# A change to a kernel

A Trainium2 kernel in Tile for eight cores. Each change is traced through the code before it is run; then its result is given, and at the end why.

## The inputs

From the reference program:

~~~python
kernel_name = 'mk_adaln_d1_jaxref_r4_69b49a'
~~~

The reference program's inputs, by name, type and shape, before any split over the cores:

~~~text
L0_attn_out: bfloat16 [4, 2048, 256]
L0_attn_Ww: bfloat16 [256, 256]
L0_attn_Wr: bfloat16 [256, 256]
L0_attn_decay: bfloat16 [4]
L0_attn_log_alpha: bfloat16 [4]
L0_ffn_w1_w: bfloat16 [1024, 256]
L0_ffn_w1_s: bfloat16 [1024]
L0_ffn_w2_w: bfloat16 [1024, 256]
L0_ffn_w2_s: bfloat16 [1024]
L0_ffn_h1_w: bfloat16 [1024, 1024]
L0_ffn_h1_s: bfloat16 [1024]
L0_ffn_h2_w: bfloat16 [1024, 1024]
L0_ffn_h2_s: bfloat16 [1024]
L0_ffn_w3_w: bfloat16 [256, 1024]
L0_ffn_w3_s: bfloat16 [256]
L0_c: bfloat16 [4, 256]
L0_wmod: bfloat16 [256, 1536]
~~~

## The kernel

This version passes the check below. Parts that the changes do not touch are left out, as marked.

~~~python
import math
import numpy as np
import ml_dtypes
import concourse.bass as bass
from concourse import mybir
from concourse.libnrt import PhysicalAddress, get_dma_mask_from_physical, logical_to_physical_core_id
BF = mybir.dt.bfloat16
F32 = mybir.dt.float32
AF = mybir.ActivationFunctionType
ALU = mybir.AluOpType
ET = mybir.EngineType
ALL8 = [list(range(8))]
NB = 4
LEVELS = (2, 4, 8, 16, 32)
def input_shard_spec():
    ab, abh = ("core_a", "core_b"), ("core_a", "core_b", "hbm")
    return {
        "L0_attn_out": (ab, None, None),
# ... lines 19 to 25 left out
        "L0_c": (ab, None),
    }
def _target(arm, r):
    ph = logical_to_physical_core_id(arm.logical - arm.logical % 8 + r, arm.node_id_4)
    pa = PhysicalAddress.from_phys(ph, node_id=arm.node_id_4)
    return dict(pid=pa.pnc, routing_id=pa.rid, dma_engine_mask=get_dma_mask_from_physical(arm.pa.phys, ph))
def _consts():
# ... lines 33 to 35 left out
    def add(name, a):
        a = np.broadcast_to(a, (128, a.shape[1])).astype(np.float32)
        off[name] = (sum(c.shape[1] for c in cols), a.shape[1])
        cols.append(a)
    add("ident", np.eye(128))
    add("hsel", (np.arange(128)[:, None] // 64 == np.arange(2)[None, :]))
    add("gt", 63.0 - p)
    add("pad", np.zeros((128, 1)))
    add("diffU", np.maximum(i - p, 0))
    add("diffL", np.maximum(p - i, 0))
    add("iota", i + 0 * p)
    add("U0", (i > p))
    add("L0", (i < p))
    add("I64", (i == p))
    add("m2L", 1.0 * (i == p) - 1.0 * ((i == p - 1) & (p % 2 == 1)))
    for s in LEVELS:
        c2 = np.array([q for q in range(64) if q % (2 * s) >= s])[None, :]
        add(f"mq{s}", -1.0 * ((c2 // (2 * s) == p // (2 * s)) & (p % (2 * s) < s)) + 1.0 * (c2 == p))
        if s < 32:
            add(f"ic{s}", 1.0 * ((i == p) & (i % (2 * s) < s)))
    return np.concatenate(cols, 1).astype(ml_dtypes.bfloat16), off
def kernel(tc, ins, outs):
# ... lines 58 to 62 left out
    V, A, P, T, SP = nc.vector, nc.scalar, nc.gpsimd, nc.tensor, nc.sync
    cnp, coff = _consts()
    cdram = nc.inline_tensor(cnp, name="ktab")
    with ExitStack() as es:
        sb = es.enter_context(tc.sbuf_pool(name="sb", bufs=1))
        wk = es.enter_context(tc.sbuf_pool(name="wk", bufs=2))
        psp = es.enter_context(tc.psum_pool(name="ps", bufs=7))
        pss = es.enter_context(tc.psum_pool(name="pss", bufs=1))
        def ps_f(shape):
            n = int(np.prod(shape[1:]))
            t = psp.tile([128, 512], F32, name="mm", tag="mm")
            return _v(t[:, 0:n], shape)
        def ps_b(shape):
            n = int(np.prod(shape[1:]))
            t = psp.tile([128, 1024], BF, name="mmb", tag="mm")
            return _v(t[:, 0:n], shape)
# ... lines 79 to 84 left out
        ct = sb.tile([128, cnp.shape[1]], BF, name="ct")
        cT = sb.tile([128, 2], BF, name="cT")
        xb = sb.tile([128, 16, 256], BF, name="xb")
        xo = sb.tile([128, 8, 256], BF, name="xo")
        wm = sb.tile([128, 2, 1536], BF, name="wm")
        Wwn = sb.tile([128, 256], BF, name="Wwn")
        Wrn = sb.tile([128, 2, 256], BF, name="Wrn")
        decb = sb.tile([128, 1], BF, name="decb")
        lab = sb.tile([128, 2], BF, name="lab")
        scb = sb.tile([128, 6], BF, name="scb")
        wAn = sb.tile([128, 512], BF, name="wAn")
        wh1n = sb.tile([128, 1024], BF, name="wh1n")
        wh2n = sb.tile([128, 1024], BF, name="wh2n")
        w3n = sb.tile([128, 2, 128], BF, name="w3n")
        xv = x_d.rearrange("(t p) c -> p t c", p=128)
        A.dma_start(out=cT[:], in_=g("c")[0].rearrange("(k p) -> p k", p=128))
        for h in range(2):
            A.dma_start(out=decb[h * 64:(h + 1) * 64, :], in_=g("attn_decay")[h:h + 1].partition_broadcast(64))
        A.dma_start(out=ct[:], in_=cdram[:, :])
# ... lines 104 to 110 left out
        SP.dma_start(out=wm[:, :, 0:512], in_=wmv[:, :, 0:512])
# ... lines 112 to 114 left out
        SP.dma_start(out=wAn[:, 0:256], in_=g("ffn_w1_w")[:, :])
        SP.dma_start(out=wAn[:, 256:512], in_=g("ffn_w2_w")[:, :])
        for j, nm in enumerate(("w1", "w2", "h1", "h2")):
            P.dma_start(out=scb[:, j:j + 1], in_=g(f"ffn_{nm}_s").rearrange("(p o) -> p o", o=1))
        P.dma_start(out=scb[:, 4:6], in_=g("ffn_w3_s").rearrange("(o p) -> p o", p=128))
        SP.dma_start(out=wh1n[:], in_=g("ffn_h1_w")[:, :])
        ldx(8, 16)
        SP.dma_start(out=wh2n[:], in_=g("ffn_h2_w")[:, :])
        SP.dma_start(out=w3n[:], in_=g("ffn_w3_w").rearrange("(o p) i -> p o i", p=128))
        SP.dma_start(out=wm[:, :, 512:1536], in_=wmv[:, :, 512:1536])
        SP.dma_start(out=Wrn[:], in_=g("attn_Wr").rearrange("(o p) i -> p o i", p=128))
        for h in range(2):
            SP.dma_start(out=lab[h * 64:(h + 1) * 64, :],
                         in_=g("attn_log_alpha").rearrange("(g h) -> h g", h=2)[h:h + 1, :].partition_broadcast(64)
                         .rearrange("b o g -> b (o g)"))
        xov = x_d.rearrange("(k q t p) c -> k q p t c", k=NB, q=2, t=2, p=128)
        for k in range(NB):
            SP.dma_start(out=xo[:, 2 * k:2 * k + 2, :],
                         in_=xov[k, bass.ds(hp_s, 1)].rearrange("q p t c -> (q p) t c"))
        def C(name):
            o, n = coff[name]
            return ct[:, o:o + n]
        ident = C("ident")
        es.enter_context(tc.manual_schedule(engines={ET.Pool, ET.PE, ET.DVE, ET.Activation}))
        hp_v = V.partition_id() % 2
        def S_(name, shape, dt=BF):
            return sb.tile(shape, dt, name=name)
        one_t = S_("one_t", [128, 1], F32)
        mh = S_("mh", [128, 8], F32)
        cf = S_("cf", [128, 2], F32)
        ce = S_("ce", [128, 2], F32)
        schl = S_("schl", [128, 2, 2])
        dec = S_("dec", [128, 4], F32)
        vec = S_("vec", [128, 2, 2], F32)
        vecn = S_("vecn", [128, 2, 2], F32)
        vec2 = S_("vec2", [128, 4], F32)
        mU = S_("mU", [128, 64], F32)
        mL = S_("mL", [128, 64], F32)
        gpT = S_("gpT", [128, 64])
        gtail = S_("gtail", [128, 2], F32)
        gCI = S_("gCI", [128, 64])
        WwT = S_("WwT", [128, 2, 128])
        rkx = S_("rkx", [128, 2049])
        tab = [S_(f"tab{k}", [128, 8, 128]) for k in range(NB)]
        Qb = [{s: S_(f"Q{s}_{k}", [128, 8, 64]) for s in LEVELS[:-1]} for k in range(2)]
        S0 = S_("S0", [128, 64])
        gat = [S_(f"gat{k}", [128, 2, 256]) for k in range(NB)]
        wA_all = S_("wA_all", [128, 8, 4, 128])
        h1_all = S_("h1_all", [128, 8, 8, 128])
        h2_all = S_("h2_all", [128, 8, 8, 128])
        w3_all = S_("w3_all", [128, 8, 256])
        obd = [nc.dram_tensor(f"obd{k}", [8, 2, 128, 256], BF) for k in range(NB - 1)]
        obuf = S_("obuf", [128, 8, 2, 256])
        st_all = S_("st_all", [128, 16, 6], F32)
        mv_all = S_("mv_all", [128, 16, 2], F32)
        rstd_all = S_("rstd_all", [128, 16], F32)
        scB = S_("scB", [128, 2, 2, 128])
        A1 = S_("A1", [128, 256])
        A0 = S_("A0", [128, 256])
        gbB = S_("gbB", [128, 256])
        mvo = S_("mvo", [128, 8, 2], F32)
        rso = S_("rso", [128, 8], F32)
        xr = S_("xr", [128, 8, 256])
        x2 = S_("x2", [128, 8, 256], F32)
        WrT = S_("WrT", [128, 2, 256])
        alf = S_("alf", [128, 2], F32)
        scf = S_("scf", [128, 6], F32)
        w3g = S_("w3g", [128, 8, 256])
        h2T = S_("h2T", [128, 2, 1024])
        st2 = S_("st2", [128, 8, 6], F32)
        mv2 = S_("mv2", [128, 8, 2], F32)
        rs2 = S_("rs2", [128, 8], F32)
        WV = [S_(f"WV{k}", [128, 8, 128]) for k in range(NB)]
        cc = es.enter_context(tc.collective(
            replica_groups=ALL8, sems=12,
            shared_outs=[wA_all[:], h1_all[:], h2_all[:], w3_all[:]] + [t[:] for t in gat] + [t.ap() for t in obd] + [obuf[:]]))
        sems = cc.sems
        cols2 = lambda ap, s: ap.rearrange("p (b two s) -> p b two s", two=2, s=s)[:, :, 1, :]
        cols1 = lambda ap, s: ap.rearrange("p (b two s) -> p b two s", two=2, s=s)[:, :, 0, :]
        half = lambda t, s, j: t[:].rearrange("p c (b two s) -> p c b two s", two=2, s=s)[:, :, :, j, :]
        pk = lambda ap, s: ap.rearrange("p (b s) -> p b s", s=s)
        pk8 = lambda ap, s: ap.rearrange("p c (b s) -> p c b s", s=s)
        H = [slice(0, 64), slice(64, 128)]
        CH = [(c, h) for c in range(8) for h in H]
        bc8 = lambda ap, n: ap.unsqueeze(1).to_broadcast([128, 8, n])
        rsq = lambda o, n: P.tensor_tensor(out=o, in0=o, in1=mh[:, 0:n], op=ALU.pow)
        ts = lambda o, i, s1, op0, s2=None, op1=None: V.tensor_scalar(
            out=o, in0=i, scalar1=s1, scalar2=s2, op0=op0, **({"op1": op1} if op1 is not None else {}))
# ... lines 203 to 397 stand in the diff
                starts.append(state["S"])
                for h in H:
# ... lines 400 to 422 stand in the diff
                i = i0 + t
                T.matmul(pw_[:, t, :], lhsT=ident, rhs=xo[:, i, :], start=True, stop=False)
                T.matmul(pw_[:, t, :], lhsT=ident, rhs=xr[:, i, :], start=False, stop=False)
# ... lines 426 to 571 stand in the diff
                    cc.remote_dma(obuf[:, r, :, :].rearrange("p t c -> p (t c)"), ot[:].rearrange("p t c -> p (t c)"),
                                  remote_sem=sems[8 + k], **_target(arm, 0))
                else:
                    cc.remote_dma(obd[k].ap()[r].rearrange("t p c -> p t c"), ot[:],
                                  remote_sem=sems[8 + k], **_target(arm, 0))
                if r == 0:
                    ob = obuf[:] if k == NB - 1 else obd[k].ap()
                    cc.wait_inc(sems[8 + k], 4 * 16 + 4 * 8, acquire=[ob])
                    for rr in range(8):
                        o0 = 512 * k + 256 * (rr % 2)
                        if k == NB - 1:
                            SP.dma_start(out=out[rr // 2, o0:o0 + 256, :].rearrange("(t p) c -> p t c", p=128),
# ... lines 584 to 631 stand in the diff
~~~

## The check

Each version is built for the chip and then run in the instruction-level simulator with its race detector on. The run must end, and the outputs must be finite and agree with the reference within bounds. A version can fail by a data race, a semaphore race, a deadlock, NaN or inf, wrong values, a read of memory that it has not written, or a refusal by the build. The simulator fills memory that was never written with NaN and refuses most reads of bytes that still belong to an earlier tile. Tile gives a tile its slot at its first write; tiles of one tag take their slots in the order in which the code first writes them, while other ready work may be reordered; a deadlock over slots is found when the kernel is built. The race detector takes semaphore waits and drains, with what follows from them, as order. Queue order serves between TensorE's matmuls and transposes, except in the row-tile case below; on another engine it does not order a compute instruction's write after an earlier compute instruction's read, whatever the distance. It also counts as data races, when nothing orders them, two engines on one PSUM bank and 32-partition quadrant, reads included; two matmuls from different row tiles of one tiling mode into one bank and quadrant; and two Pool instructions in which different Q7 cores both read or both write the same 16 partitions, the cores being counted from each operand's start partition. A wait on an engine's compute instruction covers its earlier compute instructions. Most reads of SBUF or PSUM bytes last written under another tensor's name are refused, padding included.

## Change 1, to the kernel above

~~~diff
--- before.py
+++ after.py
@@ -203,195 +203,230 @@
         tt = lambda o, a, b, op: V.tensor_tensor(out=o, in0=a, in1=b, op=op)
         MUL, ADD, SUB = ALU.mult, ALU.add, ALU.subtract
         state = {"S": S0[:]}
+        PP = 0.27
+        def y(eng, cost, needs=(), gives=None, acq=(), rel=(), par=False):
+            return eng, cost, needs, gives, acq, rel, par
         def th_setup():
-            yield [("V", .2), ("A", 1.5)], ["c"], None
+            yield y("V", .3, ["c"])
             V.memset(one_t[:], 1.0)
             V.memset(mh[:], -0.5)
             V.memset(rkx[:, 0:1], 0.0)
             V.memset(S0[:], 0.0)
             ts(dec[:, 0:1], decb[:], -1.0, MUL)
             tt(dec[:, 1:2], dec[:, 0:1], decb[:], ALU.min)
+            yield y("A", 1.5, [], "csilu")
             A.activation(ce[:], cT[:], AF.Exp, scale=-1.0)
             A.activation(dec[:, 1:2], dec[:, 1:2], AF.Exp)
-            yield [("A", 1.4), ("V", .1)], [], None
+            yield y("A", 1.4)
             A.activation(dec[:, 1:2], dec[:, 1:2], AF.Ln, bias=one_t[:])
+            yield y("V", .15)
             V.scalar_tensor_tensor(out=dec[:, 2:3], in0=decb[:], scalar=0.0, in1=dec[:, 1:2], op0=ALU.min, op1=SUB)
             ts(dec[:, 3:4], dec[:, 2:3], 64.0, MUL)
-            yield [("A", 2.3)], ["ct"], "exps"
+            yield y("A", 2.3, ["ct"])
             lng = dec[:, 2:3]
             A.activation(gtail[:, 0:1], C("gt"), AF.Exp, scale=lng)
             A.activation(gtail[:, 1:2], dec[:, 3:4], AF.Exp)
             A.activation(mL[:], C("diffL"), AF.Exp, scale=lng)
             A.activation(mU[:], C("diffU"), AF.Exp, scale=lng)
             A.activation(gpT[:], C("iota"), AF.Exp, scale=lng)
-            yield [("V", .5)], [], "tabs"
+            yield y("V", .5, [], "tabs")
             tt(mL[:], mL[:], C("L0"), MUL)
             tt(mU[:], mU[:], C("U0"), MUL)
             ts(gCI[:], C("I64"), gtail[:, 1:2], MUL)
-            yield [("A", .1)], ["lab"], "alf"
+            yield y("A", .1, ["lab"], "alf")
             A.activation(alf[:], lab[:], AF.Exp)
         def th_mod():
-            yield [("V", .5)], ["csilu"], None
+            yield y("V", .5, ["csilu"])
             ts(ce[:], ce[:], 1.0, ADD)
             V.reciprocal(ce[:], ce[:])
             tt(cf[:], cT[:], ce[:], MUL)
             V.tensor_copy(schl[:, :, 0], cf[:])
             tt(schl[:, :, 1], cf[:], schl[:, :, 0], SUB)
-            yield [("PE", .3), ("V", .4)], ["wm"], "vec"
+            yield y("PE", .3, ["wm"], acq=["mm"])
             pv = ps_f([128, 4, 2])
             for j in range(4):
                 for k in range(2):
                     T.matmul(pv[:, j, :], lhsT=wm[:, k, j * 128:(j + 1) * 128], rhs=schl[:, k, :], start=k == 0, stop=k == 1)
+            yield y("V", .4, [], "vec", rel=["mm"])
             V.tensor_reduce(out=vecn[:].rearrange("p m h -> p (m h)"), in_=pv, axis=mybir.AxisListType.X, op=ADD)
             ts(vecn[:, 1, :], vecn[:, 1, :], 1.0, ADD)
             V.tensor_copy(vec[:, :, 0:1], vecn[:, :, bass.ds(hp_v, 1)])
             V.tensor_copy(vec[:, :, 1:2], vecn[:, :, bass.ds(1 - hp_v, 1)])
-            yield [("PE", .15), ("V", .2)], ["Ww"], "WwT"
+            yield y("PE", .15, ["Ww"], acq=["mm"])
             pw = ps_b([128, 2, 128])
             for h in range(2):
                 T.transpose(pw[:, h, :], Wwn[:, h * 128:(h + 1) * 128], ident)
+            yield y("V", .2, [], "WwT", rel=["mm"])
             V.tensor_copy(WwT[:], pw)
         def th_q(k):
             for s in LEVELS[:-1]:
-                yield [("P", .55)], ["ct"], f"q{k}_{s}"
+                yield y("P", .55, ["ct"], f"q{k}_{s}")
                 P.tensor_copy(Qb[k][s][:], C(f"ic{s}").unsqueeze(1).to_broadcast([128, 8, 64]))
-        X_, ATT = {}, {}
+        def th_gc():
+            for k in range(NB):
+                yield y("P", .55, ["tabs"], f"gc{k}")
+                P.tensor_copy(tab[k][:, :, 64:128], bc8(gCI[:], 64))
+        ATT, PRE = {}, {}
         def th_prep(k):
             ts4 = range(4 * k, 4 * k + 4)
             rs = rstd_all[:, 4 * k:4 * k + 4]
             for t in ts4:
-                yield [("V", .35)], [f"x{k}"], None
+                yield y("V", .335, [f"x{k}"], par=t % 4 < 3)
                 V.bn_stats(st_all[:, t, :], xb[:, t, :])
-            yield [("V", .4)], [], None
+            yield y("V", .4)
             for t in ts4:
                 V.bn_aggr(mv_all[:, t, :], st_all[:, t, :])
             ts(rs, mv_all[:, 4 * k:4 * k + 4, 1], 1e-5, ADD)
-            yield [("P", 1.0)], [], None
+            yield y("P", 1.0)
             rsq(rs, 4)
-            yield [("V", 1.05), ("PE", .3)], [], None
+            yield y("V", 1.05, [], acq=["pre"])
             xh = wk.tile([128, 4, 256], BF, name="xh")
-            tp = ps_b([128, 2, 512])
             for t in range(4):
                 ts(xh[:, t, :], xb[:, 4 * k + t, :], mv_all[:, 4 * k + t, 0:1], SUB, rs[:, t:t + 1], MUL)
+            yield y("PE", .5, [], acq=["mm"])
+            tp = ps_b([128, 2, 512])
             for h in range(2):
                 for t in range(4):
                     T.transpose(tp[:, h, t * 128:(t + 1) * 128], xh[:, t, h * 128:(h + 1) * 128], ident)
-            yield [("V", .45), ("A", .55), ("PE", .1), ("V", .1)], ["vec"], None
+            yield y("V", .45, ["vec"], f"hT0_{k}")
             hT = wk.tile([128, 2, 512], BF, name="hT")
+            ts(hT[:, 0, :], tp[:, 0, :], vec[:, 1, 0:1], MUL, vec[:, 0, 0:1], ADD)
+            PRE[k] = (tp, hT)
+            yield y("A", .52)
             sq = wk.tile([128, 512], BF, name="sq")
-            ts(hT[:, 0, :], tp[:, 0, :], vec[:, 1, 0:1], MUL, vec[:, 0, 0:1], ADD)
             A.activation(sq[:], hT[:, 0, :], AF.Square)
+            yield y("PE", .15, [], acq=["mm"])
             pq = ps_f([128, 4, 2])
             for t in range(4):
                 T.matmul(pq[:, t, :], lhsT=sq[:, t * 128:(t + 1) * 128], rhs=C("hsel"), start=True, stop=True)
+            yield y("V", .08, rel=["mm"])
             iv = wk.tile([128, 8], F32, name="iv")
             ivh = wk.tile([128, 8], BF, name="ivh")
             ts(iv[:], pq.rearrange("p a b -> p (a b)"), 1e-24, ALU.max)
-            yield [("P", 1.65)], [], f"iv{k}"
+            yield y("P", 1.62)
             P.tensor_tensor(out=ivh[:], in0=iv[:], in1=mh[:], op=ALU.pow)
-            yield [("A", .7)], [], None
+            yield y("A", .52)
+            ivb = wk.tile([128, 8, 64], BF, name="ivb")
+            A.copy(ivb[:], ivh[:].unsqueeze(2).to_broadcast([128, 8, 64]))
+            yield y("PE", .3, [], acq=["mm"])
+            pi = ps_f([128, 512])
+            for t in range(4):
+                T.matmul(pi[:, t * 128:(t + 1) * 128], lhsT=ivb[:, 2 * t:2 * t + 2, :].rearrange("p a b -> p (a b)"),
+                         rhs=ident, start=True, stop=True)
+            yield y("V", .6, [f"rk{k - 1}"] if k else [], f"rk{k}", rel=["mm", "pre"])
+            c0 = 512 * k
+            tt(rkx[:, 1 + c0:513 + c0], hT[:, 0, :], pi, MUL)
+        def th_v(k):
+            yield y("A", .66, [f"hT0_{k}"], rel=["mm"])
+            tp, hT = PRE[k]
             A.activation(hT[:, 1, :], tp[:, 1, :], AF.Identity, scale=vec[:, 1, 1:2], bias=vec[:, 0, 1:2])
-            yield [("PE", .9), ("A", .5)], ["WwT"], f"v{k}"
+            yield y("PE", .95, ["WwT"], acq=["mm"])
             pV = ps_f([128, 8, 64])
             for c in range(8):
                 for j, h in enumerate(H):
                     for q in range(2):
                         T.matmul(pV[h, c, :], lhsT=hT[:, q, c * 64:(c + 1) * 64], rhs=WwT[:, q, j * 64:(j + 1) * 64],
                                  start=q == 0, stop=q == 1)
+            yield y("A", .5, [], f"v{k}", rel=["mm"])
             A.copy(WV[k][:, :, 64:128], pV)
-            yield [("A", .5), ("PE", .25), ("V", .6)], [f"iv{k}", f"rk{k - 1}" if k else "x0"], f"rk{k}"
-            ivb = wk.tile([128, 8, 64], BF, name="ivb")
-            A.copy(ivb[:], ivh[:].unsqueeze(2).to_broadcast([128, 8, 64]))
-            pi = ps_f([128, 512])
-            for t in range(4):
-                T.matmul(pi[:, t * 128:(t + 1) * 128], lhsT=ivb[:, 2 * t:2 * t + 2, :].rearrange("p a b -> p (a b)"),
-                         rhs=ident, start=True, stop=True)
-            c0 = 512 * k
-            tt(rkx[:, 1 + c0:513 + c0], hT[:, 0, :], pi, MUL)
         def th_side(k):
             c0 = 512 * k
-            yield [("PE", .25), ("V", .35), ("A", .5)], [f"gA{k}", "tabs", f"v{k}"], None
+            yield y("PE", PP, [f"att{k}", "tabs", f"v{k}"], acq=["mm"])
             IG = wk.tile([128, 8, 128], BF, name="IG")
             ATT[k] = {"IG": IG}
             tw = ps_b([128, 8, 64])
             for c, h in CH:
                 T.transpose(tw[h, c, :], rkx[h, c0 + 64 * c:c0 + 64 * c + 64], ident[h, h])
+            yield y("V", .33, par=True)
             ts(WV[k][:, :, 0:64], tw, -1.0, MUL)
+            yield y("A", .57, rel=["mm"])
             A.activation(IG[:, :, 64:128], tw, AF.Identity, scale=gtail[:, 0:1])
-            yield [("PE", .25), ("V", .6)], [], f"side{k}"
+            yield y("PE", PP, acq=["mm"])
             pB = ps_f([128, 8, 64])
             for c, h in CH:
                 s = c0 + 64 * c
                 T.matmul(pB[h, c, :], lhsT=rkx[h, s:s + 64], rhs=rkx[h, s + 1:s + 65], start=True, stop=True)
+            yield y("V", .6, [], f"side{k}", rel=["mm"])
             tt(IG[:, :, 0:64], pB, bc8(mU[:], 64), MUL)
         def th_tab(k):
-            yield [("P", .55)], ["tabs", f"rk{k}"], None
-            P.tensor_copy(tab[k][:, :, 64:128], bc8(gCI[:], 64))
-            yield [("P", 1.1)], [], f"tab{k}"
-            P.tensor_tensor(out=tab[k][:, :, 0:64], in0=rkx[:, 1 + 512 * k:513 + 512 * k].rearrange("p (c i) -> p c i", i=64),
-                            in1=bc8(gpT[:], 64), op=MUL)
+            yield y("V", .35, ["tabs", f"gc{k}", f"rk{k}"], f"tab{k}")
+            tt(tab[k][:, :, 0:64], rkx[:, 1 + 512 * k:513 + 512 * k].rearrange("p (c i) -> p c i", i=64), bc8(gpT[:], 64), MUL)
         def th_att(k):
             c0 = 512 * k
-            yield [("PE", .25), ("V", 1.3)], [f"rk{k}", "tabs"] + ([f"sc{k - 2}"] if k > 1 else []), f"gA{k}"
+            yield y("PE", PP, [f"rk{k}", "tabs"], f"att{k}", acq=["mm", "att"])
             pA = ps_f([128, 8, 64])
             for c, h in CH:
                 s = c0 + 64 * c
                 T.matmul(pA[h, c, :], lhsT=rkx[h, s:s + 64], rhs=rkx[h, s:s + 64], start=True, stop=True)
+            yield y("V", .6, rel=["mm"])
             N = wk.tile([128, 8, 64], BF, name="N")
-            Y = wk.tile([128, 8, 64], BF, name="Y")
+            tt(N[:], pA, bc8(mL[:], 64), MUL)
+            yield y("V", .34)
+            tt(N[:], N[:], bc8(C("I64"), 64), ADD)
+            yield y("V", .34)
             X = wk.tile([128, 8, 64], BF, name="X")
-            tt(N[:], pA, bc8(mL[:], 64), MUL)
-            tt(N[:], N[:], bc8(C("I64"), 64), ADD)
             tt(X[:], N[:], bc8(C("m2L"), 64), MUL)
-            yield [("PE", .25), ("A", .5)], [], None
+            yield y("PE", PP, acq=["mm"])
             py0 = ps_b([128, 8, 64])
             for c, h in CH:
                 T.transpose(py0[h, c, :], X[h, c, :], ident[h, h])
+            yield y("A", .48, rel=["mm"])
+            Y = wk.tile([128, 8, 64], BF, name="Y")
             A.copy(Y[:], py0)
             for s in LEVELS:
                 last = s == 32
-                yield [("PE", .25), ("V", .35)], [] if last else [f"q{k % 2}_{s}"], None
+                yield y("PE", PP, [] if last else [f"q{k % 2}_{s}"], acq=["mm"])
                 pQ = ps_f([128, 8, 32])
                 for c, h in CH:
                     T.matmul(pk(pQ[h, c, :], s), lhsT=N[h, c, :], rhs=cols2(Y[h, c, :], s), start=True, stop=True)
+                yield y("V", .335, rel=["mm"])
                 Q = wk.tile([128, 8, 32], BF, name="Qlast") if last else Qb[k % 2][s]
                 qd = pk8(Q[:], s) if last else half(Q, s, 1)
                 tt(qd, pk8(pQ, s), pk8(bc8(C(f"mq{s}"), 32), s), MUL)
-                yield [("PE", .25 if last else .5), ("A", .3 if last else .55)], [], f"inv{k}" if last else None
+                yield y("PE", PP, acq=["mm"])
                 pY = ps_f([128, 8, 32])
                 for c, h in CH:
                     rq = pk(Q[h, c, :], s) if last else cols2(Q[h, c, :], s)
                     T.matmul(pk(pY[h, c, :], s), lhsT=X[h, c, :], rhs=rq, start=True, stop=True)
-                if not last:
+                if last:
+                    yield y("A", .27, [], f"inv{k}", rel=["mm"])
+                    A.copy(half(Y, s, 1), pk8(pY, s))
+                else:
+                    yield y("A", .27, [], rel=["mm"], par=True)
+                    A.copy(half(Y, s, 1), pk8(pY, s))
+                    yield y("PE", PP, acq=["mm"])
                     pX = ps_f([128, 8, 32])
                     for c, h in CH:
                         T.matmul(pk(pX[h, c, :], s), lhsT=Q[h, c, :], rhs=cols1(X[h, c, :], s), start=True, stop=True)
-                A.copy(half(Y, s, 1), pk8(pY, s))
-                if not last:
+                    yield y("A", .27, [], rel=["mm"], par=True)
                     A.copy(half(X, s, 0), pk8(pX, s))
-            yield [("PE", .5), ("A", .5)], [f"side{k}"], None
-            PU = wk.tile([128, 8, 128], BF, name="PU")
+            PU = RM = None
             IG = ATT[k]["IG"]
             for q in range(2):
+                yield y("PE", 2 * PP, [f"inv{k}", f"side{k}"], acq=["mm"])
+                if q == 0:
+                    PU = wk.tile([128, 8, 128], BF, name="PU")
                 pp = ps_f([128, 4, 128])
                 for c in range(4):
                     for h in H:
                         T.matmul(pp[h, c, :], lhsT=Y[h, 4 * q + c, :], rhs=WV[k][h, 4 * q + c, :], start=True, stop=True)
+                yield y("VA"[1 - q], .55, [], rel=["mm"], par=q == 0)
                 (A.copy if q == 0 else V.tensor_copy)(PU[:, 4 * q:4 * q + 4, :], pp)
-            yield [("PE", .9), ("A", .5)], [f"tab{k}"], f"RM{k}"
-            RM = wk.tile([128, 8, 128], BF, name="RM")
             for q in range(2):
+                yield y("PE", 4 * PP, [f"tab{k}"], acq=["mm"])
+                if q == 0:
+                    RM = wk.tile([128, 8, 128], BF, name="RM")
                 pp = ps_f([128, 4, 128])
                 for c in range(4):
                     for h in H:
                         T.matmul(pp[h, c, :], lhsT=PU[h, 4 * q + c, 0:64], rhs=IG[h, 4 * q + c, :], start=True, stop=False)
                         T.matmul(pp[h, c, :], lhsT=ident[h, h], rhs=tab[k][h, 4 * q + c, :], start=False, stop=True)
+                yield y("VA"[1 - q], .55, [], rel=["mm"], par=q == 0)
                 (A.copy if q == 0 else V.tensor_copy)(RM[:, 4 * q:4 * q + 4, :], pp)
-            Sb = None
+            Sb = pS8 = None
             starts = []
-            pS8 = None
             for c in range(8):
-                yield [("PE", .12), ("V", .15)], [f"sc{k - 1}"] if k and not c else [], f"scan{k}" if c == 7 else None
+                yield y("PE", .15, [f"sc{k - 1}"] if k and not c else [])
                 if c == 0:
                     Sb = wk.tile([128, 8, 64], BF, name="Sb")
                     pS8 = pss.tile([128, 8, 64], F32, name="pS8")
@@ -400,23 +435,26 @@
                     T.matmul(pS8[h, c, :], lhsT=IG[h, c, 64:128], rhs=PU[h, c, 64:128], start=True, stop=False)
                 for h in H:
                     T.matmul(pS8[h, c, :], lhsT=RM[h, c, 64:128], rhs=state["S"][h, :], start=False, stop=True)
-                V.tensor_copy(Sb[:, c, :], pS8[:, c, :])
+                yield y("A", .16, [], f"sc{k}" if c == 7 else None)
+                A.copy(Sb[:, c, :], pS8[:, c, :])
                 state["S"] = Sb[:, c, :]
-            yield [("PE", .5), ("A", .5)], [], f"sc{k}"
+            yield y("PE", 2 * PP, acq=["mm"])
             pO = ps_f([128, 8, 64])
             for c, h in CH:
                 T.matmul(pO[h, c, :], lhsT=PU[h, c, 64:128], rhs=IG[h, c, 0:64], start=True, stop=False)
                 T.matmul(pO[h, c, :], lhsT=starts[c][h, :], rhs=RM[h, c, 0:64], start=False, stop=True)
+            yield y("A", .48, rel=["mm"])
             oT = wk.tile([128, 512], BF, name="oT")
             A.copy(oT[:], pO.rearrange("p c i -> p (c i)"))
-            yield [("P", 3.5)], ["wsend"], f"ex{k}"
+            yield y("P", 2.5, ["wsend"], f"ex{k}", rel=["att"])
             for arm in tc.SwitchCoreId([ET.Pool], n=128):
                 r = arm.logical % 8
                 for q in range(2):
                     cc.remote_dma(gat[k][:, r % 2, :], oT[:, q * 256:(q + 1) * 256], remote_sem=sems[4 + k],
                                   **_target(arm, r - r % 2 + q))
             cc.wait_inc(sems[4 + k], 32, acquire=[gat[k][:]])
-            yield [("PE", .95), ("V", .9), ("P", .7)], ["WrT", f"res{k}"], None
+        def th_post(k):
+            yield y("PE", 1.1, ["WrT", f"res{k}", f"ex{k}"], acq=["mm"])
             i0 = 2 * k
             pw_ = ps_f([128, 2, 256])
             for t in range(2):
@@ -426,146 +464,168 @@
                 for gq in range(2):
                     T.matmul(pw_[:, t, :], lhsT=gat[k][:, gq, t * 128:(t + 1) * 128], rhs=WrT[:, gq, :],
                              start=False, stop=gq == 1)
+            yield y("V", 1.0)
             for t in range(2):
                 V.bn_stats(st2[:, i0 + t, :], pw_[:, t, :])
+            for t in range(2):
                 V.bn_aggr(mv2[:, i0 + t, :], st2[:, i0 + t, :])
             r2 = rs2[:, i0:i0 + 2]
             ts(r2, mv2[:, i0:i0 + 2, 1], 1e-5, ADD)
+            yield y("P", .66, par=True)
+            rsq(r2, 2)
+            yield y("A", .5, rel=["mm"])
             A.copy(x2[:, i0:i0 + 2, :], pw_)
-            rsq(r2, 2)
-            yield [("V", .5), ("PE", .25), ("A", .4)], ["vec2"], f"post{k}"
-            tp = ps_b([128, 2, 256])
+            yield y("V", .6)
             xh2 = wk.tile([128, 2, 256], BF, name="xh2")
             for t in range(2):
                 i = i0 + t
                 ts(xh2[:, t, :], x2[:, i, :], mv2[:, i, 0:1], SUB, rs2[:, i:i + 1], MUL)
+            yield y("PE", .25, acq=["mm"])
+            tp = ps_b([128, 2, 256])
+            for t in range(2):
                 for h in range(2):
                     T.transpose(tp[:, h, t * 128:(t + 1) * 128], xh2[:, t, h * 128:(h + 1) * 128], ident)
+            yield y("V", .3, ["vec2"], par=True)
             ts(h2T[:, 0, k * 256:(k + 1) * 256], tp[:, 0, :], vec2[:, 2:3], MUL, vec2[:, 0:1], ADD)
+            yield y("A", .4, [], f"post{k}", rel=["mm"])
             A.activation(h2T[:, 1, k * 256:(k + 1) * 256], tp[:, 1, :], AF.Identity, scale=vec2[:, 3:4], bias=vec2[:, 1:2])
+        lst = ((wAn, 4, wA_all), (wh1n, 8, h1_all), (wh2n, 8, h2_all), (w3n, 2, w3_all))
         def th_weights():
-            yield [("V", .1), ("A", 2.0)], ["wts"], None
+            yield y("V", .15, ["wts"])
             V.tensor_copy(scf[:], scb[:])
             ts(scf[:, 1:2], scf[:, 1:2], 0.5, MUL)
-            for j in range(2):
-                A.activation(wAn[:, j * 256:(j + 1) * 256], wAn[:, j * 256:(j + 1) * 256], AF.Identity, scale=scf[:, j:j + 1])
-            A.activation(wh1n[:], wh1n[:], AF.Identity, scale=scf[:, 2:3])
-            lst = ((wAn, 4, wA_all), (wh1n, 8, h1_all), (wh2n, 8, h2_all), (w3n, 2, w3_all))
             for j, (src, n, dst) in enumerate(lst):
-                yield [("PE", .056 * n), ("V", .1 + .065 * n)], [], None
-                if j == 1:
-                    A.activation(wh2n[:], wh2n[:], AF.Identity, scale=scf[:, 3:4])
+                yield y("A", .12 * n)
+                if j == 0:
+                    for q in range(2):
+                        A.activation(wAn[:, q * 256:(q + 1) * 256], wAn[:, q * 256:(q + 1) * 256], AF.Identity, scale=scf[:, q:q + 1])
+                elif j < 3:
+                    A.activation(src[:], src[:], AF.Identity, scale=scf[:, j + 1:j + 2])
+                else:
                     for o in range(2):
                         A.activation(w3n[:, o, :], w3n[:, o, :], AF.Identity, scale=scf[:, 4 + o:5 + o])
+                yield y("PE", .08 * n, acq=["mm"])
                 pt = ps_b([128, n, 128])
                 s2 = src[:] if j < 3 else src[:].rearrange("p o i -> p (o i)")
                 for q in range(n):
                     T.transpose(pt[:, q, :], s2[:, q * 128:(q + 1) * 128], ident)
+                yield y("A", .07 + .107 * n, rel=["mm"])
                 snd = S_(f"snd{j}", [128, n * 128])
-                V.tensor_copy(snd[:], pt.rearrange("p a b -> p (a b)"))
-                yield [("P", .3)], [], "wsend" if j == 3 else None
+                A.copy(snd[:], pt.rearrange("p a b -> p (a b)"))
+                yield y("P", .3, [], "wsend" if j == 3 else None)
                 d = dst[:].rearrange("p r a b -> p r (a b)") if j < 3 else dst[:]
                 cc.remote_dma_broadcast_einops(d, snd[:], remote_sem=sems[j], repeat="R p f -> S p R f")
-            yield [("P", .2)], ["post0"], "wgot"
+            yield y("P", .2, ["ex0"], "wgot")
             for j, (src, n, dst) in enumerate(lst):
                 cc.wait_inc(sems[j], 16, acquire=[dst[:]])
-            yield [("V", 1.3)], ["WrT"], "w3g"
+            yield y("V", 1.3, ["WrT"], "w3g")
             tt(w3g[:], w3_all[:], bc8(gbB[:], 256), MUL)
         def th_modb():
-            yield [("PE", .5), ("V", 1.0)], ["vec", "wm2"], "vec2"
+            yield y("PE", .5, ["vec", "wm2"], acq=["mm"])
             pv2 = ps_f([128, 4, 2])
             for j in range(4):
                 for k in range(2):
                     T.matmul(pv2[:, j, :], lhsT=wm[:, k, 768 + j * 128: 896 + j * 128], rhs=schl[:, k, :],
                              start=k == 0, stop=k == 1)
+            yield y("V", .5, [], "vec2", rel=["mm"])
             V.tensor_reduce(out=vec2[:], in_=pv2, axis=mybir.AxisListType.X, op=ADD)
             ts(vec2[:, 2:4], vec2[:, 2:4], 1.0, ADD)
             V.tensor_copy(scB[:], schl[:].unsqueeze(3).to_broadcast([128, 2, 2, 128]))
-            yield [("PE", 2.0), ("A", .5)], [], None
-            pm = ps_f([128, 512])
+            kj = [(k, j) for k in range(2) for j in range(2)]
+            yield y("PE", 1.0, acq=["mm"])
             pg = ps_f([128, 512])
-            kj = [(k, j) for k in range(2) for j in range(2)]
-            for n, (k, j) in enumerate(kj):
-                T.matmul(pm, lhsT=scB[:, k, j, :], rhs=wm[:, k, 0:512], start=n == 0, stop=n == 3)
             for o, c in ((0, 512), (256, 1280)):
                 for n, (k, j) in enumerate(kj):
                     T.matmul(pg[:, o:o + 256], lhsT=scB[:, k, j, :], rhs=wm[:, k, c:c + 256], start=n == 0, stop=n == 3)
+            yield y("A", .5, rel=["mm"])
             gg2 = wk.tile([128, 512], F32, name="gg2", tag="s1")
             sgB = wk.tile([128, 512], F32, name="sgB", tag="s1")
             A.copy(gg2[:], pg)
-            yield [("V", .9)], [], None
+            yield y("V", .6)
             ts(sgB[:], gg2[:], 0.0, ALU.is_ge, 2.0, MUL)
+            yield y("V", .6)
             V.scalar_tensor_tensor(out=gg2[:], in0=gg2[:], scalar=-1.0, in1=gg2[:], op0=MUL, op1=ALU.max)
+            yield y("V", .35)
             ts(gg2[:], gg2[:], 0.25, ALU.max)
-            yield [("V", .6)], [], None
+            yield y("V", .6)
             V.scalar_tensor_tensor(out=gg2[:], in0=sgB[:], scalar=-1.0, in1=gg2[:], op0=ADD, op1=MUL)
-            yield [("V", .8)], [], None
+            yield y("PE", 1.0, acq=["mm"])
+            pm = ps_f([128, 512])
+            for n, (k, j) in enumerate(kj):
+                T.matmul(pm, lhsT=scB[:, k, j, :], rhs=wm[:, k, 0:512], start=n == 0, stop=n == 3)
+            yield y("V", .35)
             V.scalar_tensor_tensor(out=A1[:], in0=pm[:, 256:512], scalar=1.0, in1=gg2[:, 0:256], op0=ADD, op1=MUL)
+            yield y("V", .35, rel=["mm"])
             tt(A0[:], pm[:, 0:256], gg2[:, 0:256], MUL)
+            yield y("V", .2)
             V.tensor_copy(gbB[:], gg2[:, 256:512])
-            yield [("PE", .25), ("V", .7)], ["alf"], "WrT"
+            yield y("PE", .3, ["alf"], acq=["mm"])
             pr = ps_b([128, 2, 256])
             for gq in range(2):
                 for o in range(2):
                     T.transpose(pr[:, gq, o * 128:(o + 1) * 128], Wrn[:, o, gq * 128:(gq + 1) * 128], ident)
             for gq in range(2):
+                yield y("V", .35, [], "WrT" if gq else None, rel=["mm"] if gq else [])
                 V.scalar_tensor_tensor(out=WrT[:, gq, :], in0=pr[:, gq, :], scalar=alf[:, gq:gq + 1], in1=gg2[:, 0:256],
                                        op0=MUL, op1=MUL)
         def th_res(k):
-            yield [("V", .15)], [f"rk{k}", "WrT"], None
+            yield y("V", .15, [f"rk{k}", "WrT"])
             mk = mv_all[:, 4 * k:4 * k + 4, :].rearrange("p (q t) c -> p q (t c)", q=2)
             V.tensor_copy(mvo[:, 2 * k:2 * k + 2, :].rearrange("p t c -> p (t c)").unsqueeze(1), mk[:, bass.ds(hp_v, 1), :])
             rk_ = rstd_all[:, 4 * k:4 * k + 4].rearrange("p (q t) -> p q t", q=2)
             V.tensor_copy(rso[:, 2 * k:2 * k + 2].unsqueeze(1), rk_[:, bass.ds(hp_v, 1), :])
             for t in range(2 * k, 2 * k + 2):
-                yield [("V", .65)], [], f"res{k}" if t % 2 else None
+                yield y("V", .26)
                 xt = wk.tile([128, 256], BF, name="xt")
                 ts(xt[:], xo[:, t, :], mvo[:, t, 0:1], SUB, rso[:, t:t + 1], MUL)
-                tt(xt[:], xt[:], A1[:], MUL)
-                tt(xr[:, t, :], xt[:], A0[:], ADD)
+                yield y("P", .63)
+                P.tensor_tensor(out=xt[:], in0=xt[:], in1=A1[:], op=MUL)
+                yield y("P", .63, [], f"res{k}" if t % 2 else None)
+                P.tensor_tensor(out=xr[:, t, :], in0=xt[:], in1=A0[:], op=ADD)
         def th_ffn(b):
             sl_ = slice(256 * b, 256 * b + 256)
-            g0 = None
+            g0 = g1 = g2 = None
             for r in range(0, 8, 2):
-                yield [("PE", 1.05), ("A", .5), ("V", 1.2)], [f"post{b}", "wgot"] + ([f"out{b - 2}"] if b > 1 else []), None
-                if g0 is None:
-                    g0 = wk.tile([128, 8, 256], BF, name=f"g0_{b}", tag="g0")
-                    g1 = wk.tile([128, 8, 256], BF, name=f"g1_{b}", tag="g1")
                 ab = []
                 for m in range(2):
+                    yield y("FF", .53, [f"post{b}", "wgot"] + ([f"out{b - 2}"] if b > 1 else []), acq=["mm"])
+                    if g0 is None:
+                        g0 = wk.tile([128, 8, 256], BF, name=f"g0_{b}", tag="g0")
+                        g1 = wk.tile([128, 8, 256], BF, name=f"g1_{b}", tag="g1")
                     pa = ps_f([128, 2, 256])
                     ab.append(pa)
                     for j in range(2):
                         for q in range(2):
                             T.matmul(pa[:, j, :], lhsT=wA_all[:, r + j, 2 * m + q, :], rhs=h2T[:, q, sl_],
                                      start=q == 0, stop=q == 1)
-                s1 = wk.tile([128, 512], F32, name="s1", tag="s1")[:].rearrange("p (a b) -> p a b", a=2)
-                u1 = wk.tile([128, 2, 256], BF, name="u1")
-                A.activation(s1, ab[0], AF.Tanh, scale=0.5)
-                V.scalar_tensor_tensor(out=u1[:], in0=s1, scalar=1.0, in1=ab[0], op0=ADD, op1=MUL)
-                tt(g0[:, r:r + 2, :], ab[1], u1[:], MUL)
-            g2 = None
-            for w, src, li in ((h1_all, g0, 1), (h2_all, g1, 2)):
-                if li == 2:
-                    g2 = wk.tile([128, 8, 256], BF, name=f"g2_{b}", tag="g0")
-                dst = g1 if li == 1 else g2
+                SIL.setdefault(b, []).append((r, ab, g0))
+                EVT(f"sil{b}_{r}")
+            for w, li in ((h1_all, 1), (h2_all, 2)):
+                src = g0 if li == 1 else g1
                 for r in range(0, 8, 2):
                     pa = None
                     for j in range(2):
-                        yield [("PE", 1.05), ("A", .5)], [], None
+                        yield y("FF", 1.06, [f"sg{b}_4" if li == 1 else f"ge{b}_1_4"], f"mm{b}_{li}_{r}" if j else None,
+                                acq=[] if j else ["mm"])
                         if j == 0:
                             pa = ps_f([128, 2, 256])
+                        if li == 2 and g2 is None:
+                            g2 = wk.tile([128, 8, 256], BF, name=f"g2_{b}", tag="g0")
                         for q in range(8):
                             T.matmul(pa[:, j, :], lhsT=w[:, r + j, q, :], rhs=src[:, q, :], start=q == 0, stop=q == 7)
-                    A.activation(dst[:, r:r + 2, :], pa, AF.Gelu)
-            yield [("PE", 2.1), ("V", .7), ("P", 1.0)], ["w3g"], f"out{b}"
-            k = b
+                    GEL[b, li, r] = (pa, (g1 if li == 1 else g2)[:, r:r + 2, :])
             ot = wk.tile([128, 2, 256], BF, name="ot")
-            py = ps_f([128, 2, 256])
+            py = None
             for t in range(2):
+                yield y("FF", 1.06, ["w3g", f"ge{b}_2_4"], acq=[] if t else ["mm"])
+                if t == 0:
+                    py = ps_f([128, 2, 256])
                 for q in range(8):
                     T.matmul(py[:, t, :], lhsT=g2[:, q, t * 128:(t + 1) * 128], rhs=w3g[:, q, :], start=q == 0, stop=q == 7)
+            k = b
+            yield y("V", .65, rel=["mm"])
             tt(ot[:], py, x2[:, 2 * k:2 * k + 2, :], ADD)
+            yield y("P", .6, [], f"out{b}")
             for arm in tc.SwitchCoreId([ET.Pool, ET.SP], n=128):
                 r = arm.logical % 8
                 if k == NB - 1:
@@ -584,48 +644,81 @@
                                          in_=obuf[:, rr, :, :])
                         else:
                             SP.dma_start(out=out[rr // 2, o0:o0 + 256, :], in_=ob[rr].rearrange("t p c -> (t p) c"))
-        LAT = 0.2
+        SIL, GEL = {}, {}
+        def th_silu(b):
+            for n, r in enumerate(range(0, 8, 2)):
+                yield y("A", .5, [f"sil{b}_{r}"], acq=["s1"])
+                _, ab, g0 = SIL[b][n]
+                s1 = wk.tile([128, 512], F32, name="s1", tag="s1")[:].rearrange("p (a b) -> p a b", a=2)
+                A.activation(s1, ab[0], AF.Tanh, scale=0.5)
+                yield y("V", .62, rel=["mm"])
+                u1 = wk.tile([128, 2, 256], BF, name="u1")
+                V.scalar_tensor_tensor(out=u1[:], in0=s1, scalar=1.0, in1=ab[0], op0=ADD, op1=MUL)
+                yield y("V", .6, [], f"sg{b}_{r}", rel=["mm", "s1"])
+                tt(g0[:, r:r + 2, :], ab[1], u1[:], MUL)
+        def th_gelu(b):
+            for li in (1, 2):
+                for r in range(0, 8, 2):
+                    yield y("A", .48, [f"mm{b}_{li}_{r}"], f"ge{b}_{li}_{r}", rel=["mm"])
+                    A.activation(GEL[b, li, r][1], GEL[b, li, r][0], AF.Gelu)
+        LAT, SWITCH = 0.22, 0.15
         ev = {"c": 12.0, "ct": 13.2, "x0": 13.3, "wm": 14.8, "x1": 16.5, "Ww": 17.0, "wts": 20.0, "x2": 22.5,
-              "x3": 22.5, "wm2": 27.0, "lab": 28.0, "csilu": 13.6}
-        thr, bias = [], []
-        def add(t, b):
+              "x3": 22.5, "wm2": 27.0, "lab": 28.0}
+        slots = {"mm": [0.0] * 7, "att": [0.0] * 2, "pre": [0.0] * 2, "s1": [0.0] * 2}
+        thr, prio = [], []
+        def add(t, p):
             thr.append(t)
-            bias.append(b)
-        add(th_setup(), 0.0)
-        add(th_mod(), 0.0)
+            prio.append(p)
+        add(th_setup(), -1)
+        add(th_mod(), -1)
+        add(th_gc(), 1.5)
         for k in range(NB):
-            add(th_prep(k), 0.5 * k)
-            add(th_att(k), 0.3 * k)
-            add(th_side(k), 0.3 * k + 0.15)
-            add(th_tab(k), 0.3 * k + 0.3)
+            add(th_prep(k), k - .2)
+            add(th_v(k), k - .1)
+            add(th_att(k), k)
+            add(th_side(k), k + .1)
+            add(th_tab(k), k + .2)
+            add(th_post(k), k - .5)
+            add(th_res(k), k + .5)
             if k < 2:
-                add(th_q(k), 0.3 + 0.5 * k)
-            if k == 1:
-                add(th_weights(), 0.8)
-                add(th_modb(), 1.2)
-            add(th_res(k), 1.2 + 0.3 * k)
+                add(th_q(k), k + .3)
+        add(th_weights(), 1.4)
+        add(th_modb(), 1.45)
         for b in range(NB):
-            add(th_ffn(b), 0.6 + 0.5 * b)
+            add(th_silu(b), 5 + b)
+            add(th_gelu(b), 5 + b)
+            add(th_ffn(b), 5 + b)
         ready = [0.0] * len(thr)
+        cur = [0.0]
+        def EVT(name):
+            ev[name] = cur[0]
         nxt = [next(t) for t in thr]
-        free = {}
+        free, mode = {}, None
         while any(n is not None for n in nxt):
-            best = None
+            cand = []
             for i, n in enumerate(nxt):
-                if n is None or any(e not in ev for e in n[1]):
+                if n is None or any(e not in ev for e in n[2]) or any(len(slots[a]) == 0 for a in n[4]):
                     continue
-                st = max([ready[i], free.get(n[0][0][0], 0.0)] + [ev[e] for e in n[1]])
-                if best is None or st + bias[i] < best[0] - 1e-6:
-                    best = (st + bias[i], i, st)
-            _, i, t = best
-            stages, _, gives = nxt[i]
-            for e, c in stages:
-                t = max(t, free.get(e, 0.0)) + c
-                free[e] = t
-                t += LAT
-            ready[i] = t
+                eng = "PE" if n[0] == "FF" else n[0]
+                st = max([ready[i], free.get(eng, 0.0)] + [ev[e] for e in n[2]] + [min(slots[a]) for a in n[4]])
+                cand.append((st, prio[i], i, eng))
+            assert cand, [n for n in nxt if n is not None]
+            st0, _, _, eng0 = min(cand)
+            st, _, i, eng = min((c for c in cand if c[3] == eng0 and c[0] <= st0 + 0.2), key=lambda c: (c[1], c[0]))
+            what, cost, _, gives, acq, rel, par = nxt[i]
+            if eng == "PE":
+                if mode is not None and (what == "FF") != mode:
+                    cost += SWITCH
+                mode = what == "FF"
+            t = st + cost
+            free[eng] = t
+            for a in acq:
+                slots[a].remove(min(slots[a]))
+            for a in rel:
+                slots[a].append(t)
+            cur[0] = t + LAT
             if gives:
-                ev[gives] = t
+                ev[gives] = t + LAT
             nxt[i] = next(thr[i], None)
-        if False:
-            print(ev, free)
+            same = nxt[i] is not None and (nxt[i][0] == what)
+            ready[i] = st if par else t + (0.0 if same else LAT)
~~~

### Trace

**Step 1. The diff, hunk by hunk.**
- `y(...)` now yields one single-engine step each, with needed events, an event given, and counted slots (`mm` 7, `att` 2, `pre` 2, `s1` 2).
- `th_setup`, `th_mod`: the same operations, split. `th_gc` is new: it writes `tab[k][:, :, 64:128]` on Pool.
- `th_prep` and `th_v`: split; `tp` and `hT` pass between them through `PRE[k]`.
- `th_side`, `th_tab`: split; the `tab` product moves from Pool to VectorE.
- `th_att`: split; the scan copy from `pS8` moves to ScalarE; `sc{k}` is given before `pO`.
- `th_post`: a separate thread, with PSUM tiles `pw_` and `tp`.
- `th_weights`, `th_modb`, `th_res`: split; the `snd` copies go to ScalarE and two products per tile in `th_res` go to Pool.
- `th_ffn`: matmuls only. New `th_silu` writes `g0`; new `th_gelu` writes `g1` and `g2`.
- Scheduler: it picks the earliest simulated start, then priority within 0.2 on that engine.

**Step 2. `mm` slot counts.** A tile first written while seven older ones still have readers emitted later could hang the build. `pv`, `pw`, `pq`, `pi`, `pV`, `tw`, `pB`, `pA`, `py0`, `pQ`, `pY`, `pX`, both `pp` pairs and `pO` each have one `acq` and one `rel`. `tp` of prep is acquired at the transposes and released by the first step of `th_v`. The two `ab` tiles are acquired per `m` and released by the two VectorE steps of `th_silu`. `pr` is released at `gq == 1`. A step with no free slot is skipped by `len(slots[a]) == 0`, so live tiles never exceed 7.

**Step 3. `wk` tags, two slots each.** `IG`, `PU`, `RM`, `N`, `X`, `Y` live between `acq=["mm", "att"]` and `rel=["att"]`, so at most two exist. `xh`, `sq`, `iv`, `ivh`, `ivb` die before `rel=["mm", "pre"]`. `hT` outlives `pre` until `pV`; `x2` arrives at 22.5 and `Ww` at 17.0, which leaves `th_v(0)` and its lower priority number well ahead. `gg2` and `sgB` use tag `s1` without counting it, but `silu` follows `post`, which follows `WrT`, given by the last step that reads `gg2`.

**Step 4. `pS8`.** Is the ScalarE copy of column group c in conflict with the PE write of group c+1 in the same bank? The Trainium skill says two engines on one bank and quadrant collide. Tile puts same-bank accesses of two engines within a tensor in order, and emission is matmul, copy, matmul, so the order exists. The next `start=True` clears bits only, never the copied data.

**Step 5. New engine placements.** Pool in `th_res` reads `xt`, `A1`, `A0`, all SBUF bf16, and writes `xr` in SBUF. `th_tab` on VectorE reads `rkx` and `gpT`, both SBUF. The `snd` copies read PSUM on ScalarE, which is allowed. `tab` columns 64 to 127 come from `th_gc`, with event `gc{k}` needed by `th_tab`, and `RM` needs `tab{k}`.

**Step 6. Who writes `g0` before the h1 matmul reads it.** The writer is `tt(g0[:, r:r + 2, :], ab[1], u1[:], MUL)`, giving `sg{b}_{r}` for r = 0, 2, 4, 6. The reader is `for q in range(8): T.matmul(pa[:, j, :], ..., rhs=src[:, q, :]`, which takes all of q = 0 to 7 in its first trip (r = 0, j = 0). Its need is `sg{b}_4`, which covers rows 0 to 5. Rows 6 and 7 come with `sg{b}_6`.

Does the schedule still emit r = 6 first? `th_silu` is one thread. If the r = 4 product ends at time t, the r = 6 tanh starts at t + 0.22, its first VectorE step at t + 0.94, and its product at t + 1.56 or later. The matmul becomes ready at t + 0.22. Only a busy PE or a lack of slots would reverse that, so this place depends on the load.

**Step 7. `g1` before h2.** The reader needs `ge{b}_1_4` and again reads q = 0 to 7. Rows 6 and 7 are written by the gelu of r = 6, which needs `mm{b}_1_6`, given by the last h1 step. Let that PE step end at t. The event stands at t + 0.22, so the gelu starts no earlier than t + 0.22. The next step of `th_ffn` has the same kind `"FF"`, so `ready[i]` is t with no LAT. The r = 4 gelu was ready at about t - 2.12 + 0.22, so `ge{b}_1_4` is normally long past. With a slot free, the h2 step has start t and is chosen by `st0, _, _, eng0 = min(cand)` before the gelu.

Its body then emits matmuls with `rhs=g1[:, 6, :]` and `g1[:, 7, :]` while no write to those rows has been emitted.

**Step 8. `g2` before the output matmul.** The same pattern stands in `["w3g", f"ge{b}_2_4"]` against `lhsT=g2[:, q, t * 128:(t + 1) * 128]` for q = 0 to 7. The output step starts at t and the r = 6 gelu at t + 0.22. For the last block, with no other PE thread remaining, nothing occupies PE in that 0.22; `mm` slots have been returned by the earlier gelus.

**Step 9. Does Tile close this?** Tile tracks dependencies from the emitted order. A read emitted before its write gets no read-after-write wait; the later gelu becomes a write after a read. So the matmul really runs on rows 6 and 7 with nothing of this tile in them. For block 0, `g1` takes a `wk` slot not used before under its tag, which is never-written memory; a `g1` or `g2` slot that is reused holds an earlier tile's bytes. No cycle arises, since the gelu only waits for the matmul.

**Step 10. Weighing.** Step 7 and step 8 follow from the scheduler's own arithmetic on nearly any load, and step 6 is probable. The `Sb` slot (with `sc{k}` now given before `pO`) is a remote deadlock risk, since `pO` of the earlier block has the lower priority number. The slot counts, bank order and placements close. The forecast is a read of tile bytes that were never written or belong to an earlier tile, most likely first in the FFN of block 0; a NaN report would be the same fault seen later.

Verdict before the run: it reads memory that it has not written, or goes out of bounds (chance of passing: 6 in 100).

### Result

The version read memory that it had not written, or went out of bounds.

~~~text
concourse.bass_interp.WorkerFailure: Worker process crashed during simulation: 1 (exit code 1), 2 (exit code 1), 3 (exit code 1), 4 (exit code 1), 5 (exit code 1), 6 (exit code 1), 7 (exit code 1), 8 (exit code 1)
Worker 1 raised RuntimeError: Attempt to read data for sbuf tensor g0_0_2047 (id: 142) accessed memory that's uninitialized
(The other workers' errors are in this exception's `raised`, and on stderr.)
~~~

## Trying a fix

Step 6 found this fault: the message's g0_0 is block 0's g0, whose rows 6 and 7 wait on sg0_6, while the h1 matmul needs only sg0_4. Steps 7 and 8 name the same slip for g1 and g2, so all three needs must name the r = 6 event.

~~~diff
--- before.py
+++ after.py
@@ -606,5 +606,5 @@
                     pa = None
                     for j in range(2):
-                        yield y("FF", 1.06, [f"sg{b}_4" if li == 1 else f"ge{b}_1_4"], f"mm{b}_{li}_{r}" if j else None,
+                        yield y("FF", 1.06, [f"sg{b}_6" if li == 1 else f"ge{b}_1_6"], f"mm{b}_{li}_{r}" if j else None,
                                 acq=[] if j else ["mm"])
                         if j == 0:
@@ -618,5 +618,5 @@
             py = None
             for t in range(2):
-                yield y("FF", 1.06, ["w3g", f"ge{b}_2_4"], acq=[] if t else ["mm"])
+                yield y("FF", 1.06, ["w3g", f"ge{b}_2_6"], acq=[] if t else ["mm"])
                 if t == 0:
                     py = ps_f([128, 2, 256])
~~~

Each of th_silu and th_gelu emits in the order r = 0, 2, 4, 6, so its last event puts all eight rows before the reader. The awaited steps need no slot that the waiting step holds. The later emission order changes, so slots of xt, Sb or g0, which no counter guards, could still deadlock, and the crash may have hidden a race; the schedule before the first h1 step stays the one that built. Chance of passing: 77 in 100.

The patched version passed the check.

The run confirms the three events together, not each alone; nothing was run on a chip. The patch cures the fault: it puts the emission of each reader behind the writes of all eight rows. Since an event orders emission only, a matmul on an early row may still run before r = 6 is written. One correction to the cause: "wait on sg0_6" reverses it, as those rows' writer gives that event.

## Why change 1 failed

An event here only orders emission, and Tile derives waits from accesses already emitted; that rule comes from the code and Tile's dependency tracking. Before the change, `th_ffn` emitted writers and matmuls in one thread, in program order, so no event was needed. A chip would be harmed (not run): Tile would hold the later `tt` until the matmul had read, so the matmul would consume leftover SBUF bytes.

The trace in hindsight. The forecast was right, and step 6 decided it: its t + 0.22 against t + 1.56 recounts correctly. Step 1 has two slips that do not touch the forecast: `th_ffn` is not "matmuls only", since it keeps the VectorE `tt` into `ot` and the Pool sends, and of the two operations per tile that `th_res` moves to Pool one is a product and the other a sum. Step 10 called step 6 only "probable" and ranked steps 7 and 8 higher; the run stopped at step 6's tile, which is read first, so it does not test that ranking. The early reads of `g1` and `g2` were not reached in the failing version, though the patched version changes their events too. Step 10's `Sb` slot doubt is settled: both versions were built, and a deadlock over slots is found when the kernel is built.

To carry over. When a change turns emission order into hand-written events, compare the rows each event vouches for with every row its consumer reads; Tile makes no read wait for a write emitted after it.
